# A change to a kernel

A Trainium2 kernel in Tile. Each change is traced through the code before it is run; then its result is given, and at the end why.

## The inputs

The reference program's inputs, by name, type and shape:

~~~text
x: float32 [16, 256, 256]
ctx_1024: float32 [16, 256, 256]
mask_BxS2_bk1: bool [16, 256]
L0_attn_A: float32 [64, 64]
L0_attn_Bm: float32 [256, 64]
L0_attn_W_imp: float32 [256, 64]
L0_attn_W_router: float32 [64, 256]
L0_attn_compress: float32 [64, 256, 128]
L0_attn_K: float32 [8192, 128]
L0_attn_V: float32 [8192, 256]
L0_xattn_Wq: float32 [256, 1024]
L0_xattn_Wkv: float32 [256, 2048]
L0_xattn_Wo: float32 [1024, 256]
L0_xattn_bo: float32 [256]
L0_ffn_controller: float32 [256, 32, 4]
L0_ffn_f1: float32 [256, 32, 4, 32]
L0_ffn_bias: float32 [32, 4, 32]
L0_ffn_f2: float32 [32, 4, 32, 256]
~~~

## The kernel

This version passes the check below. Parts that the changes do not touch are left out, as marked.

~~~python
# ... lines 1 to 4 stand in the diff
from concourse._compat import with_exitstack
F32 = mybir.dt.float32
FR = mybir.dt.float32r
BF = mybir.dt.bfloat16
U32 = mybir.dt.uint32
U8 = mybir.dt.uint8
AF = mybir.ActivationFunctionType
ALU = mybir.AluOpType
AX = mybir.AxisListType
PSUM = bass.MemoryType.PSUM
DRAM = bass.MemoryType.DRAM
B, S, D, T = 16, 256, 256, 4096
NT = T // 128
R, NC, NK, SD = 128, 64, 8192, 64
H, DH = 16, 64
E5 = 148.4131591025766
EM5 = 0.006737946999085467
@with_exitstack
def decoder(ctx, tc, x, xT, cT, mT, AT, BmT, WiT, WrT, comp, KT, V, Wq, Wkv, Wo, bo,
            ctl, f1, fb, f2, ident, tie, bd4, out):
    nc = tc.nc
    vec, act, pool, pe, sp = nc.vector, nc.scalar, nc.gpsimd, nc.tensor, nc.sync
    def mm3(ps, lh, ll, rh, rl, start, stop):
        pe.matmul(ps, lh, rh, start=start, stop=False)
        pe.matmul(ps, lh, rl, start=False, stop=False)
        pe.matmul(ps, ll, rh, start=False, stop=stop)
    cst = ctx.enter_context(tc.tile_pool(name="cst", bufs=1))
    dr = ctx.enter_context(tc.tile_pool(name="dr", bufs=1, space=DRAM))
    idt = cst.tile([128, 128], F32, name="idt")
    sp.dma_start(idt, ident)
    mhalf = cst.tile([128, 1], F32, name="mhalf")
# ... lines 36 to 46 stand in the diff
    itd = dr.tile([128, 128, D], F32, name="itd")
    def layernorm(dst, y, sm):
        st = sm.tile([128, 6], F32, name="ln_st", tag="ln_st")
        vec.bn_stats(st, y)
        mv = sm.tile([128, 2], F32, name="ln_mv", tag="ln_mv")
        vec.bn_aggr(mv, st)
        rs = sm.tile([128, 1], F32, name="ln_rs", tag="ln_rs")
        pool.tensor_scalar(rs, mv[:, 1:2], 1e-5, None, ALU.add)
        pool.tensor_tensor(rs, rs, mhalf, ALU.pow)
        vec.tensor_scalar(dst, y, mv[:, 0:1], rs, ALU.subtract, ALU.mult)
    def routing():
        with tc.tile_pool(name="cmp", bufs=1) as cp, ExitStack() as es:
            p1 = es.enter_context(tc.tile_pool(name="p1", bufs=1))
            pw = es.enter_context(tc.tile_pool(name="p1w", bufs=2))
            ps_c = es.enter_context(tc.tile_pool(name="ps_c", bufs=2, space=PSUM))
            ps_r = es.enter_context(tc.tile_pool(name="ps_r", bufs=2, space=PSUM))
            ps_a = es.enter_context(tc.tile_pool(name="ps_a", bufs=1, space=PSUM))
            xh = p1.tile([128, 2, T], FR, name="xh")
            xl = p1.tile([128, 2, T], FR, name="xl")
            wr = p1.tile([128, 2, 128], FR, name="wr")
            wrf = p1.tile([128, 2, 64], F32, name="wrf")
            sp.dma_start(wrf, WrT.rearrange("(c p) n -> p c n", p=128))
            Tk = p1.tile([64, 128], F32, name="T1")
            sp.dma_start(Tk[:, 0:64], AT)
            sp.dma_start(Tk[:, 64:128], AT)
            bmt = p1.tile([64, 256], F32, name="bmt")
            sp.dma_start(bmt, BmT)
            wit = p1.tile([64, 256], F32, name="wit")
            sp.dma_start(wit, WiT)
            for g in range(8):
                xf = pw.tile([128, 2, 512], F32, name="xf")
                sp.dma_start(xf, xT[:, g * 512:(g + 1) * 512].rearrange("(c p) t -> p c t", p=128))
                act.copy(xh[:, :, g * 512:(g + 1) * 512], xf)
                vec.tensor_tensor(xl[:, :, g * 512:(g + 1) * 512], xf, xh[:, :, g * 512:(g + 1) * 512], ALU.subtract)
            act.copy(wr[:, :, 0:64], wrf)
            vec.tensor_tensor(wr[:, :, 64:128], wrf, wr[:, :, 0:64], ALU.subtract)
            ch, cl = [], []
            for c in range(8):
                cf = cp.tile([128, 2048], F32, name="cf", bufs=2)
                sp.dma_start(cf, comp[:, c * 2048:(c + 1) * 2048])
                h_ = cp.tile([128, 2048], FR, name="ch", bufs=3)
                l_ = cp.tile([128, 2048], FR, name="cl", bufs=3)
                ch.append((cf, h_))
                cl.append(l_)
            def split_comp(c):
                cf, h_ = ch[c]
                act.copy(h_, cf)
                vec.tensor_tensor(cl[c], cf, h_, ALU.subtract)
            def powers(Tm, nm):
                st = p1.tile([128, 16, 64], F32, name=f"st{nm}")
                vec.tensor_copy(st[0:64, 0, :], idt[0:64, 0:64])
                vec.tensor_copy(st[64:128, 0, :], idt[64:128, 64:128])
                m = 1
                while m < 16:
                    ps = ps_c.tile([128, 512], F32, name="chain", tag="chain")
                    pe.matmul(ps[:, 0:m * 64], Tm, st[0:64, 0:m, :].rearrange("p k e -> p (k e)"), start=True, stop=True)
                    vec.tensor_copy(st[:, m:2 * m, :].rearrange("p k e -> p (k e)"), ps[:, 0:m * 64])
                    ps2 = ps_c.tile([128, 512], F32, name="chain", tag="chain")
                    pe.matmul(ps2[0:64, 0:128], st[0:64, m, :], Tm, start=True, stop=True)
# ... lines 106 to 109 left out
                return st, Tm
# ... lines 111 to 113 left out
            for dc in range(2):
                for hf in range(2):
# ... lines 116 to 119 left out
                    act.copy(W2[:, dc, hf * 8:hf * 8 + 8, 0:64], psv)
                    vec.tensor_tensor(W2[:, dc, hf * 8:hf * 8 + 8, 64:128], psv, W2[:, dc, hf * 8:hf * 8 + 8, 0:64], ALU.subtract)
            vps = ps_a.tile([128, 256], F32, name="vps")
            n = 0
            for i in range(16):
                for dc in range(2):
                    for src in (xh, xl):
# ... lines 127 to 142 left out
            for dc in range(2):
                vec.tensor_copy(hpm[:, dc, 0:976:65], hpp[:, dc, :])
                vec.tensor_tensor(hpm[:, dc, 32:1008:65], hpp[:, dc, :], hpm[:, dc, 0:976:65], ALU.subtract)
            ips = ps_a.tile([64, 256], F32, name="ips")
            n = 0
            for b in range(B):
                for dc in range(2):
                    for src in (xh, xl):
# ... lines 151 to 154 left out
            act.copy(il, ips[32:48, :])
            lg = p1.tile([16, 256], F32, name="lg")
            vec.tensor_tensor(lg, ips[0:16, :], il, ALU.add)
            nm = p1.tile([16, 1], F32, name="nm")
            vec.tensor_reduce(nm, lg, AX.X, ALU.max)
            vec.tensor_scalar(nm, nm, -1.0, None, ALU.mult)
            ss = p1.tile([16, 1], F32, name="ss")
            act.activation(il, lg, AF.Exp, bias=nm, accum_out=ss)
            vec.reciprocal(ss, ss)
            vec.tensor_scalar(il, il, ss, None, ALU.mult)
# ... lines 165 to 168 left out
            for g in range(NT // 4):
                rp = ps_r.tile([128, 4, 2, 64], F32, name="rp")
                for k in range(4):
                    t = g * 4 + k
                    n = 0
                    for dc in range(2):
                        for src in (xh, xl):
# ... lines 176 to 178 left out
                vec.tensor_reduce(er[:, g * 4:g * 4 + 4, :], rp.rearrange("p k a n -> p k n a"), AX.X, ALU.add)
            mx = p1.tile([128, NT], F32, name="mx")
            vec.tensor_reduce(mx, er, AX.X, ALU.max)
            vec.tensor_tensor(er, er, mx.unsqueeze(2).broadcast_to([128, NT, 64]), ALU.subtract)
            ed = p1.tile([128, NT, 2, 64], F32, name="ed")
            for a in range(2):
                act.activation(ed[:, :, a, :], er, AF.Exp)
            vec.tensor_reduce(mx, ed[:, :, 0, :], AX.X, ALU.add)
            vec.reciprocal(mx, mx)
            rI = p1.tile([128, 2, 16], F32, name="rI")
            vec.tensor_tensor(rI, tps, mx.rearrange("p (b h) -> p h b", h=2), ALU.mult)
            nps = ps_a.tile([128, 64], F32, name="nps", tag="hps")
            for b in range(B):
                for hf in range(2):
                    pe.matmul(nps[:, b:b + 1], ed[:, b * 2 + hf].rearrange("p a n -> p (a n)"),
                              rI[:, hf, b:b + 1], start=(hf == 0), stop=(hf == 1))
            nw = p1.tile([128, 16], F32, name="nw")
            vec.tensor_copy(nw, nps[:, 0:16])
            on = p1.tile([64, 128], F32, name="on")
            pool.memset(on, 1.0)
            sps = ps_a.tile([128, 64], F32, name="sps", tag="vps")
            pe.matmul(sps[:, 0:16], on, nw[0:64, :], start=True, stop=True)
            rn = p1.tile([128, 16], F32, name="rn")
            vec.tensor_scalar(rn, sps[:, 0:16], 1e-8, None, ALU.add)
            vec.reciprocal(rn, rn)
            vec.tensor_tensor(nw, nw, rn, ALU.mult)
            w2 = cp.tile([128, 64], FR, name="w2")
            pool.memset(w2.bitcast(F32), 0.0)
            for g in range(2):
                r = slice(g * 64, g * 64 + 64)
                vec.tensor_copy(w2[r, g * 16:g * 16 + 16], nw[r, :])
                vec.tensor_tensor(w2[r, 32 + g * 16:48 + g * 16], nw[r, :], w2[r, g * 16:g * 16 + 16], ALU.subtract)
            for hl, src in enumerate((xh, xl)):
                for dc in range(2):
                    sp.dma_start(xsp[:, hl, dc, :], src.bitcast(F32)[:, dc, :])
            es.close()
            with tc.tile_pool(name="ps_s", bufs=4, space=PSUM) as ps_s, tc.tile_pool(name="so", bufs=2) as sop:
                for c in range(8):
                    split_comp(c)
                    so = sop.tile([64, 2048], F32, name="so")
                    for k in range(4):
                        ps = ps_s.tile([64, 512], F32, name="scp")
                        pe.matmul(ps, w2, ch[c][1][:, k * 512:(k + 1) * 512], start=True, stop=False)
                        pe.matmul(ps, w2, cl[c][:, k * 512:(k + 1) * 512], start=False, stop=True)
                        if k % 2 == 0:
                            act.copy(so[:, k * 512:(k + 1) * 512], ps)
                        else:
                            vec.tensor_copy(so[:, k * 512:(k + 1) * 512], ps)
                    sp.dma_start(scd.rearrange("l c b p r -> (l c b) p r")[:, c * 16:(c + 1) * 16, :],
                                 so.rearrange("q (p r) -> q p r", r=128))
    def layer_a():
        with ExitStack() as es:
            ent = lambda **k: es.enter_context(tc.tile_pool(**k))
            kp = ent(name="a_k", bufs=1, side="right")
            KTh = kp.tile([128, NK], FR, name="KTh")
            KTl = kp.tile([128, NK], FR, name="KTl")
            wqh = kp.tile([128, 2, 1024], FR, name="wqh")
            wql = kp.tile([128, 2, 1024], FR, name="wql")
            with tc.tile_pool(name="a_l", bufs=2) as lp:
                for c in range(4):
                    kf = lp.tile([128, 2048], F32, name="kf")
                    sl = slice(c * 2048, c * 2048 + 2048)
# ... lines 241 to 247 stand in the diff
            sm = ent(name="a_sm", bufs=3)
            psS = ent(name="psS", bufs=2, space=PSUM)
            psP = ent(name="psP", bufs=4, space=PSUM)
            def stage_split(hdst, ldst, src_f):
                act.copy(hdst, src_f)
# ... lines 253 to 263 stand in the diff
                sp.dma_start(f, Wq[dc * 128:(dc + 1) * 128, o:o + 512])
# ... lines 265 to 277 stand in the diff
                for dc in range(2):
# ... lines 279 to 322 stand in the diff
                sch = tp.tile([128, 2, 128], FR, name="sch")
                scl = tp.tile([128, 2, 128], FR, name="scl")
                stage_split(sch, scl, sc[:, 0])
                ps = psP.tile([128, 512], F32, name="pj")
                for dc in range(2):
# ... lines 328 to 404 stand in the diff
            cb = ent(name="b_c", bufs=1)
            lp = ent(name="b_l", bufs=2)
# ... lines 407 to 427 stand in the diff
            vec.tensor_tensor(ctl_, fv, cth, ALU.subtract)
            bob = cb.tile([128, D], F32, name="bob")
            sp.dma_start(bob, bo.rearrange("(a d) -> a d", a=1).broadcast_to([128, D]))
            tieb = cb.tile([128, 32], F32, name="tieb")
            sp.dma_start(tieb, tie.rearrange("(a d) -> a d", a=1).broadcast_to([128, 32]))
            mu = cb.tile([128, 2, 16], U8, name="mu")
            sp.dma_start(mu, mT.rearrange("(c p) b -> p c b", p=128))
            ub = cb.tile([128, 2, 16], F32, name="ub")
            vec.tensor_copy(ub, mu)
            vec.tensor_scalar(ub, ub, E5 - EM5, EM5, ALU.mult, ALU.add)
            vts = []
            for k in range(2):
                vh = cb.tile([128, 2, H, 128], FR, name=f"vh{k}")
# ... lines 441 to 506 stand in the diff
                    sp.dma_start(x2d[b][ts_, :], y)
                    hl = op.tile([128, 2, D], FR, name="hl")
                    act.copy(hl[:, 0, :], y)
                    pool.tensor_tensor(hl[:, 1, :], y, hl[:, 0, :], ALU.subtract)
                    sp.dma_start(x2s[b][ts_], hl.bitcast(F32))
                    pt = psO.tile([128, 512], F32, name="po")
                    for dc in range(2):
                        pe.transpose(pt[:, dc * 128:(dc + 1) * 128], y[:, dc * 128:(dc + 1) * 128], idt)
                    ptv = pt[:, 0:256].rearrange("p (c t) -> p c t", c=2)
                    act.copy(x2T[0][:, :, ts_], ptv)
                    vec.tensor_tensor(x2T[1][:, :, ts_], ptv, x2T[0][:, :, ts_], ALU.subtract)
# ... lines 518 to 530 stand in the diff
            cf = ent(name="f_c", bufs=1)
            dp = ent(name="f_d", bufs=2)
            wk = ent(name="f_w", bufs=2)
            sm = ent(name="f_sm", bufs=3)
            psD = ent(name="psD", bufs=2, space=PSUM)
            psI = ent(name="psI", bufs=2, space=PSUM)
            psN = ent(name="psN", bufs=2, space=PSUM)
            psT = ent(name="psT", bufs=2, space=PSUM)
            m4 = cf.tile([128, 4], F32, name="m4")
            sp.dma_start(m4, bd4)
            fbt = cf.tile([128, 32], F32, name="fbt")
            sp.dma_start(fbt, fb)
            pn = cf.tile([128, NT, 128], BF, name="pn")
            for b in range(B):
                pm = wk.tile([128, 256], F32, name="pm")
                sp.dma_start(pm, pmd[b])
                for tt in range(2):
                    ps = psT.tile([128, 512], F32, name="pt")
                    pe.transpose(ps[:, 0:128], pm[:, tt * 128:(tt + 1) * 128], idt)
                    act.copy(pn[:, b * 2 + tt, :], ps[:, 0:128])
            for hf in range(2):
                dsp = dp.tile([128, 2, 64, 128], F32, name="dsp")
                for t in range(NT):
                    xs = wk.tile([128, 2, D], FR, name="xs", bufs=3)
                    sp.dma_start(xs.bitcast(F32), x2s[t // 2][(t % 2) * 128:(t % 2) * 128 + 128])
                    bdt = wk.tile([128, 4, 64], FR, name="bdt")
                    vec.tensor_tensor(bdt, pn[:, t, hf * 64:hf * 64 + 64].unsqueeze(1).broadcast_to([128, 4, 64]),
                                      m4.unsqueeze(2).broadcast_to([128, 4, 64]), ALU.mult)
                    ps = psD.tile([128, 2, 256], F32, name="pd")
                    for dc in range(2):
                        for hl in range(2):
                            pe.matmul(ps[:, dc, :], xs[:, hl, dc * 128:(dc + 1) * 128], bdt.rearrange("p g e -> p (g e)"),
                                      start=(hl == 0), stop=(hl == 1))
                    src = ps.rearrange("p c (g e) -> p c e g", g=4)
                    if t % 2 == 0:
                        act.copy(dsp[:, :, :, t * 4:t * 4 + 4], src)
                    else:
                        vec.tensor_copy(dsp[:, :, :, t * 4:t * 4 + 4], src)
                for k in range(16):
                    kb = hf * 16 + k
                    f1t = wk.tile([128, 2, 128], F32, name="f1t", bufs=3)
                    sp.dma_start(f1t, f1[:, kb * 128:(kb + 1) * 128].rearrange("(c p) n -> p c n", p=128))
                    f2f = wk.tile([128, D], F32, name="f2f", bufs=3)
                    sp.dma_start(f2f, f2[kb * 128:(kb + 1) * 128, :])
                    f2h = wk.tile([128, D], FR, name="f2h")
                    f2l = wk.tile([128, D], FR, name="f2l")
                    act.copy(f2h, f2f)
                    pool.tensor_tensor(f2l, f2f, f2h, ALU.subtract)
                    ps = psI.tile([128, 128], F32, name="pi")
                    for e in range(4):
                        for dc in range(2):
                            pe.matmul(ps[e * 32:(e + 1) * 32, :], f1t[:, dc, e * 32:(e + 1) * 32],
                                      dsp[:, dc, k * 4 + e, :], start=(dc == 0), stop=(dc == 1),
                                      tile_position=(0, e * 32))
# ... lines 585 to 589 left out
                    pool.tensor_tensor(il, inn, ih, ALU.subtract)
                    bh = wk.tile([128, 4, 128], FR, name="bh")
                    bl = wk.tile([128, 4, 128], FR, name="bl")
                    for eng, dst, src in ((vec, bh, ih), (pool, bl, il)):
                        eng.tensor_tensor(dst, src.unsqueeze(1).broadcast_to([128, 4, 128]),
                                          m4.unsqueeze(2).broadcast_to([128, 4, 128]), ALU.mult)
                    it = wk.tile([128, 4, D], F32, name="it")
                    for e2 in range(2):
                        pq = psN.tile([128, 2, 256], F32, name="pn")
                        for e in range(2):
                            mm3(pq[:, e, :], bh[:, e2 * 2 + e, :], bl[:, e2 * 2 + e, :], f2h, f2l, True, True)
                        if e2 == 0:
                            act.copy(it[:, 0:2, :], pq)
# ... lines 603 to 605 left out
            for t in range(NT):
                pm = wk.tile([128, 128], F32, name="pm2", bufs=3)
                sp.dma_start(pm, pmd[t // 2][:, (t % 2) * 128:(t % 2) * 128 + 128])
                ii = wk.tile([128, 4, D], F32, name="ii", bufs=3)
                sp.dma_start(ii, itd[t * 4:(t + 1) * 4].rearrange("g e d -> e g d"))
                x2 = wk.tile([128, D], F32, name="x2", bufs=3)
# ... lines 612 to 616 left out
                y = wk.tile([128, D], F32, name="y", bufs=3)
                vec.tensor_tensor(y, ps[:, 0:256], x2, ALU.add)
                layernorm(y, y, sm)
# ... lines 620 to 624 left out
def kernel(x, ctx_1024, mask_BxS2_bk1, L0_attn_A, L0_attn_Bm, L0_attn_W_imp, L0_attn_W_router, L0_attn_compress,
           L0_attn_K, L0_attn_V, L0_xattn_Wq, L0_xattn_Wkv, L0_xattn_Wo, L0_xattn_bo, L0_ffn_controller,
           L0_ffn_f1, L0_ffn_bias, L0_ffn_f2):
    import numpy as np
    import concourse.bacc as bacc
    from concourse.bass_utils import run_bass_kernel_spmd
    a = lambda v: np.asarray(v)
    x2 = a(x).reshape(T, D)
    host = {
        "x": x2,
        "xT": x2.T,
        "cT": a(ctx_1024).reshape(T, D).T,
# ... lines 637 to 646 left out
        "Wo": a(L0_xattn_Wo),
        "bo": a(L0_xattn_bo),
        "ctl": a(L0_ffn_controller).reshape(D, 128),
        "f1": a(L0_ffn_f1).reshape(D, 4096),
        "fb": a(L0_ffn_bias).reshape(32, 128).T,
        "f2": a(L0_ffn_f2).reshape(4096, D),
# ... lines 653 to 658 left out
    for name, v in host.items():
        v = np.ascontiguousarray(v)
        arrays[f"in_{name}_dram"] = v
        args.append(nc.dram_tensor(f"in_{name}_dram", v.shape, mybir.dt.from_np(v.dtype), kind="ExternalInput").ap())
    args.append(nc.dram_tensor("out_0_dram", (T, D), F32, kind="ExternalOutput").ap())
# ... lines 664 to 666 left out
    return r.results[0]["out_0_dram"].reshape(B, S, D)
~~~

## The check

Each version is built for the chip and then run in the instruction-level simulator with its race detector on. The run must end, and the outputs must be finite and agree with the reference within bounds. A version can fail by a data race, a semaphore race, a deadlock, NaN or inf, wrong values, a read of memory that it has not written, or a refusal by the build. The simulator fills memory that was never written with NaN and refuses most reads of bytes that still belong to an earlier tile. Tile gives a tile its slot at its first write; tiles of one tag take their slots in the order in which the code first writes them, while other ready work may be reordered; a deadlock over slots is found when the kernel is built.

## Change 1, to the kernel above

~~~diff
--- before.py
+++ after.py
@@ -1,4 +1,5 @@
 from contextlib import ExitStack
+from functools import partial
 import concourse.bass as bass
 import concourse.tile as tile
 from concourse import mybir
@@ -36,11 +37,13 @@
     pool.memset(mhalf, -0.5)
     xsp = dr.tile([128, 2, 2, T], F32, name="xsp")
     scd = dr.tile([2, 2, B, 128, 128], F32, name="scd")
-    wks = dr.tile([2, 128, 2, 2048], F32, name="wks")
+    wks = dr.tile([128, 2, 2, 2048], F32, name="wks")
     x1d = [dr.tile([256, D], F32, name=f"x1d{b}") for b in range(B)]
-    qsd = [dr.tile([2, 64, H, S], F32, name=f"qsd{b}") for b in range(B)]
-    ksd = [dr.tile([2, 64, H, 512], F32, name=f"ksd{p}") for p in range(B // 2)]
+    qsd = [dr.tile([2, 8, 128, S], F32, name=f"qsd{b}") for b in range(B)]
+    ksd = [dr.tile([2, 8, 128, 512], F32, name=f"ksd{p}") for p in range(B // 2)]
     vsd = [dr.tile([2, 512, 1024], F32, name=f"vsd{p}") for p in range(B // 2)]
+    zd = [dr.tile([2048], F32, name=f"zd{m}") for m in range(2 * B)]
+    rd = [dr.tile([2048], F32, name=f"rd{m}") for m in range(2 * B)]
     x2d = [dr.tile([256, D], F32, name=f"x2d{b}") for b in range(B)]
     x2s = [dr.tile([256, 2, D], F32, name=f"x2s{b}") for b in range(B)]
     pmd = [dr.tile([128, 256], F32, name=f"pmd{b}") for b in range(B)]
@@ -241,7 +244,7 @@
                     sp.dma_start(kf, KT[:, sl])
                     act.copy(KTh[:, sl], kf)
                     vec.tensor_tensor(KTl[:, sl], kf, KTh[:, sl], ALU.subtract)
-            sp_ = ent(name="a_s", bufs=2)
+            ssp = ent(name="a_s", bufs=2)
             wp = ent(name="a_w", bufs=2)
             gp = ent(name="a_g", bufs=8)
             tp = ent(name="a_t", bufs=1)
@@ -253,11 +256,10 @@
                 pool.tensor_tensor(ldst, src_f, hdst, ALU.subtract)
             def evac_split(ps):
                 f = tp.tile([128, 512], F32, name="sf", bufs=2)
-                h_ = tp.tile([128, 512], FR, name="sh", bufs=2)
-                l_ = tp.tile([128, 512], FR, name="sl", bufs=2)
+                t = tp.tile([128, 2, 512], FR, name="st", bufs=2)
                 act.copy(f, ps)
-                stage_split(h_, l_, f)
-                return h_, l_
+                stage_split(t[:, 0, :], t[:, 1, :], f)
+                return t.bitcast(F32)
             for c in range(4):
                 f = tp.tile([128, 512], F32, name="sf", bufs=2)
                 dc, o = c // 2, (c % 2) * 512
@@ -265,13 +267,12 @@
                 stage_split(wqh[:, dc, o:o + 512], wql[:, dc, o:o + 512], f)
             for c in range(8):
                 f = tp.tile([128, 512], F32, name="sf", bufs=2)
-                h_ = tp.tile([128, 512], FR, name="sh", bufs=2)
-                l_ = tp.tile([128, 512], FR, name="sl", bufs=2)
+                t = tp.tile([128, 2, 512], FR, name="st", bufs=2)
                 dc, o = c // 4, (c % 4) * 512
                 sp.dma_start(f, Wkv[dc * 128:(dc + 1) * 128, o:o + 512])
-                stage_split(h_, l_, f)
-                sp.dma_start(wks[0, :, dc, o:o + 512], h_.bitcast(F32))
-                sp.dma_start(wks[1, :, dc, o:o + 512], l_.bitcast(F32))
+                stage_split(t[:, 0, :], t[:, 1, :], f)
+                sp.dma_start(wks[:, :, dc, o:o + 512], t.bitcast(F32))
+            cts = [None]
             def load_pair(p):
                 cth = tp.tile([128, 2, 512], FR, name="cth")
                 ctl_ = tp.tile([128, 2, 512], FR, name="ctl")
@@ -279,44 +280,35 @@
                     f = tp.tile([128, 512], F32, name="sf", bufs=2)
                     sp.dma_start(f, cT[dc * 128:(dc + 1) * 128, p * 512:(p + 1) * 512])
                     stage_split(cth[:, dc, :], ctl_[:, dc, :], f)
-                return cth, ctl_
-            def kv_units(p, cts):
-                cth, ctl_ = cts
-                units = []
-                def k_unit(c):
-                    w = wp.tile([128, 2, 2, 128], FR, name="kw")
+                cts[0] = cth, ctl_
+            def k_unit(p, c):
+                cth, ctl_ = cts[0]
+                w = wp.tile([128, 2, 2, 128], FR, name="kw")
+                sp.dma_start(w.bitcast(F32), wks[:, :, :, c * 128:(c + 1) * 128])
+                ps = psP.tile([128, 512], F32, name="pj")
+                for dc in range(2):
+                    mm3(ps, w[:, 0, dc, :], w[:, 1, dc, :], cth[:, dc, :], ctl_[:, dc, :], dc == 0, dc == 1)
+                sp.dma_start(ksd[p][:, c].rearrange("l q s -> q l s"), evac_split(ps))
+            def v_unit(p, c):
+                cth, ctl_ = cts[0]
+                w = wp.tile([128, 2, 2, 256], FR, name="vw")
+                sp.dma_start(w.bitcast(F32), wks[:, :, :, 1024 + c * 256:1280 + c * 256])
+                for tt in range(2):
+                    ps = psP.tile([128, 512], F32, name="pj")
+                    for k in range(2):
+                        tk = slice(tt * 256 + k * 128, tt * 256 + k * 128 + 128)
+                        for dc in range(2):
+                            mm3(ps[:, k * 256:(k + 1) * 256], cth[:, dc, tk], ctl_[:, dc, tk],
+                                w[:, 0, dc, :], w[:, 1, dc, :], dc == 0, dc == 1)
+                    t = evac_split(ps).rearrange("q l (k n) -> q l k n", k=2)
                     for hl in range(2):
-                        sp.dma_start(w.bitcast(F32)[:, hl], wks[hl, :, :, c * 128:(c + 1) * 128])
-                    ps = psP.tile([128, 512], F32, name="pj")
-                    for dc in range(2):
-                        mm3(ps, w[:, 0, dc, :], w[:, 1, dc, :], cth[:, dc, :], ctl_[:, dc, :], dc == 0, dc == 1)
-                    for hl, t in enumerate(evac_split(ps)):
-                        for hp in range(2):
-                            sp.dma_start(ksd[p][hl, :, 2 * c + hp, :], t.bitcast(F32)[hp * 64:(hp + 1) * 64, :])
-                def v_unit(c):
-                    w = wp.tile([128, 2, 2, 256], FR, name="vw")
-                    for hl in range(2):
-                        sp.dma_start(w.bitcast(F32)[:, hl], wks[hl, :, :, 1024 + c * 256:1280 + c * 256])
-                    for tt in range(2):
-                        ps = psP.tile([128, 512], F32, name="pj")
-                        for k in range(2):
-                            tk = slice(tt * 256 + k * 128, tt * 256 + k * 128 + 128)
-                            for dc in range(2):
-                                mm3(ps[:, k * 256:(k + 1) * 256], cth[:, dc, tk], ctl_[:, dc, tk],
-                                    w[:, 0, dc, :], w[:, 1, dc, :], dc == 0, dc == 1)
-                        for hl, t in enumerate(evac_split(ps)):
-                            sp.dma_start(
-                                vsd[p][hl, tt * 256:(tt + 1) * 256, c * 256:(c + 1) * 256].rearrange("(k q) n -> q k n", q=128),
-                                t.bitcast(F32).rearrange("q (k n) -> q k n", k=2))
-                for c in range(8):
-                    units.append(lambda c=c: k_unit(c))
-                    if c % 2:
-                        units.append(lambda c=c: v_unit(c // 2))
-                return units
+                        sp.dma_start(
+                            vsd[p][hl, tt * 256:(tt + 1) * 256, c * 256:(c + 1) * 256].rearrange("(k q) n -> q k n", q=128),
+                            t[:, hl])
             def make_q(b):
                 xb = tp.tile([128, 2, 2, 256], FR, name="xb")
                 sp.dma_start(xb.bitcast(F32), xsp[:, :, :, b * 256:(b + 1) * 256])
-                sc = tp.tile([128, 512], F32, name="sf", bufs=2).rearrange("p (l c r) -> p l c r", l=2, c=2)
+                sc = tp.tile([128, 512], F32, name="sc").rearrange("p (l c r) -> p l c r", l=2, c=2)
                 for hl in range(2):
                     sp.dma_start(sc[:, hl], scd[hl, :, b].rearrange("c p r -> p c r"))
                 pool.tensor_tensor(sc[:, 0], sc[:, 0], sc[:, 1], ALU.add)
@@ -328,77 +320,102 @@
                     mm3(ps[:, 0:256], sch[:, dc, :], scl[:, dc, :], xb[:, 0, dc, :], xb[:, 1, dc, :], dc == 0, dc == 1)
                 qh = tp.tile([128, 256], FR, name="qh", bufs=2)
                 ql = tp.tile([128, 256], FR, name="ql", bufs=2)
-                qf = tp.tile([128, 512], F32, name="sf", bufs=2)[:, 0:256]
-                act.copy(qf, ps[:, 0:256])
-                stage_split(qh, ql, qf)
-                return qh, ql
+                qf = sc[:, 1]
+                act.copy(qf, ps[:, 0:256].rearrange("p (c r) -> p c r", c=2))
+                stage_split(qh.rearrange("p (c r) -> p c r", c=2), ql.rearrange("p (c r) -> p c r", c=2), qf)
+                qs[b] = qh, ql
             sqr = 1.0 / (float(R) ** 0.5)
-            def retrieve(b, tt, q, x1T):
-                qh, ql = q
-                tk = slice(tt * 128, tt * 128 + 128)
-                xn = tp.tile([128, D], F32, name="xn", bufs=2)
-                sp.dma_start(xn, x[b * 256 + tt * 128:b * 256 + tt * 128 + 128, :])
-                s = sp_.tile([128, NK], F32, name="s")
-                for c in range(NK // 1024):
-                    ps = psS.tile([128, 1024], F32, name="ss")
-                    for k in range(2):
-                        o = slice(c * 1024 + k * 512, c * 1024 + k * 512 + 512)
-                        mm3(ps[:, k * 512:(k + 1) * 512], qh[:, tk], ql[:, tk], KTh[:, o], KTl[:, o], True, True)
-                    act.copy(s[:, c * 1024:(c + 1) * 1024], ps)
+            qs, s_, x1T, g_, y_ = {}, {}, {}, {}, {}
+            def score_chunk(n, c):
+                qh, ql = qs[n // 2]
+                tk = slice((n % 2) * 128, (n % 2) * 128 + 128)
+                if c == 0:
+                    s_[n] = ssp.tile([128, NK], F32, name="s")
+                ps = psS.tile([128, 1024], F32, name="ss")
+                for k in range(2):
+                    o = slice(c * 1024 + k * 512, c * 1024 + k * 512 + 512)
+                    mm3(ps[:, k * 512:(k + 1) * 512], qh[:, tk], ql[:, tk], KTh[:, o], KTl[:, o], True, True)
+                act.copy(s_[n][:, c * 1024:(c + 1) * 1024], ps)
+            def topk(n):
+                s = s_.pop(n)
                 m8 = sm.tile([128, 8], F32, name="m8")
                 i8 = sm.tile([128, 8], U32, name="i8")
                 vec.max(m8, s)
-                vec.max_index(i8, m8, s)
                 nm = sm.tile([128, 1], F32, name="nm")
                 vec.tensor_scalar(nm, m8[:, 0:1], -sqr, None, ALU.mult)
+                vec.max_index(i8, m8, s)
                 w = sm.tile([128, 8], F32, name="w")
                 sw = sm.tile([128, 1], F32, name="sw")
                 act.activation(w, m8, AF.Exp, bias=nm, scale=sqr, accum_out=sw)
                 vec.reciprocal(sw, sw)
                 vec.tensor_scalar(w, w, sw, None, ALU.mult)
-                y = tp.tile([128, D], F32, name="y", bufs=2)
+                gs = []
                 for k in range(8):
                     g = gp.tile([128, D], F32, name="g")
                     pool.indirect_dma_start(out=g, out_offset=None, in_=V,
                                             in_offset=bass.IndirectOffsetOnAxis(ap=i8[:, k:k + 1], axis=0))
-                    act.activation(g, g, AF.Copy, scale=w[:, k:k + 1])
-                    pool.tensor_tensor(y, xn if k == 0 else y, g, ALU.add)
+                    gs.append(g)
+                g_[n] = gs, w
+            def combine(n):
+                gs, w = g_.pop(n)
+                y = tp.tile([128, D], F32, name="y", bufs=2)
+                sp.dma_start(y, x[n * 128:n * 128 + 128, :])
+                for k in range(8):
+                    act.activation(gs[k], gs[k], AF.Copy, scale=w[:, k:k + 1])
+                    pool.tensor_tensor(y, y, gs[k], ALU.add)
                 layernorm(y, y, sm)
-                sp.dma_start(x1d[b][tt * 128:(tt + 1) * 128, :], y)
+                y_[n] = y
+            def finish(n):
+                b, tt = n // 2, n % 2
+                tk = slice(tt * 128, tt * 128 + 128)
+                y = y_.pop(n)
+                sp.dma_start(x1d[b][tk, :], y)
+                if tt == 0:
+                    x1T[b] = [tp.tile([128, 2, 256], FR, name="x1Th"), tp.tile([128, 2, 256], FR, name="x1Tl")]
                 ps = psP.tile([128, 512], F32, name="pj")
                 for dc in range(2):
                     pe.transpose(ps[:, dc * 128:(dc + 1) * 128], y[:, dc * 128:(dc + 1) * 128], idt)
-                f = tp.tile([128, 2, 128], F32, name="x1f", bufs=2)
+                f = tp.tile([128, 2, 128], F32, name="x1f")
                 act.copy(f, ps[:, 0:256].rearrange("p (c t) -> p c t", c=2))
-                stage_split(x1T[0][:, :, tk], x1T[1][:, :, tk], f)
-            def q_unit(b, x1T, c):
+                stage_split(x1T[b][0][:, :, tk], x1T[b][1][:, :, tk], f)
+            def q_unit(b, c):
                 ps = psP.tile([128, 512], F32, name="pj")
+                xh, xl = x1T[b]
                 for k in range(2):
                     m = slice((2 * c + k) * 128, (2 * c + k) * 128 + 128)
                     for dc in range(2):
                         mm3(ps[:, k * 256:(k + 1) * 256], wqh[:, dc, m], wql[:, dc, m],
-                            x1T[0][:, dc, :], x1T[1][:, dc, :], dc == 0, dc == 1)
-                for hl, t in enumerate(evac_split(ps)):
-                    for hp in range(2):
-                        sp.dma_start(
-                            qsd[b][hl, :].rearrange("d (c hp) s -> hp d c s", hp=2)[hp, :, 2 * c:2 * c + 2, :],
-                            t.bitcast(F32)[hp * 64:(hp + 1) * 64, :].rearrange("d (c s) -> d c s", c=2))
-            q = make_q(0)
-            units = []
-            for b in range(B):
-                if b % 2 == 0:
-                    units = kv_units(b // 2, load_pair(b // 2))
-                x1T = [tp.tile([128, 2, 256], FR, name="x1Th"), tp.tile([128, 2, 256], FR, name="x1Tl")]
-                qn = None
-                for tt in range(2):
-                    retrieve(b, tt, q, x1T)
-                    if tt == 0 and b + 1 < B:
-                        qn = make_q(b + 1)
-                    for u in units[(b % 2) * 6 + tt * 3:(b % 2) * 6 + tt * 3 + 3]:
-                        u()
-                for c in range(4):
-                    q_unit(b, x1T, c)
-                q = qn
+                            xh[:, dc, :], xl[:, dc, :], dc == 0, dc == 1)
+                t = evac_split(ps).rearrange("q l (c s) -> q l c s", c=2)
+                for hl in range(2):
+                    sp.dma_start(qsd[b][hl, 2 * c:2 * c + 2].rearrange("c q s -> q c s"), t[:, hl])
+            make_q(0)
+            for c in range(8):
+                score_chunk(0, c)
+            N = 2 * B
+            for n in range(N + 4):
+                fill = []
+                if n < N:
+                    topk(n)
+                    if n % 4 == 0:
+                        load_pair(n // 4)
+                    p, r = n // 4, n % 4
+                    fill += [partial(k_unit, p, 2 * r), partial(k_unit, p, 2 * r + 1), partial(v_unit, p, r)]
+                    if n % 2 == 0 and n // 2 + 1 < B:
+                        fill.insert(0, partial(make_q, n // 2 + 1))
+                if 0 <= n - 2 < N:
+                    fill.insert(0, partial(finish, n - 2))
+                if n >= 4:
+                    fill += [partial(q_unit, (n - 4) // 2, (n % 2) * 2 + k) for k in range(2)]
+                for c in range(8):
+                    if n + 1 < N:
+                        score_chunk(n + 1, c)
+                    if fill:
+                        fill.pop(0)()
+                    if c == 4 and 0 <= n - 1 < N:
+                        combine(n - 1)
+                while fill:
+                    fill.pop(0)()
     def layer_b():
         with ExitStack() as es:
             ent = lambda **k: es.enter_context(tc.tile_pool(**k))
@@ -407,21 +424,20 @@
             ep = ent(name="b_e", bufs=3)
             op = ent(name="b_o", bufs=2)
             sm = ent(name="b_sm", bufs=3)
-            psE = ent(name="psE", bufs=3, space=PSUM)
+            psE = ent(name="psE", bufs=4, space=PSUM)
             psA = ent(name="psA", bufs=2, space=PSUM)
             psO = ent(name="psO", bufs=2, space=PSUM)
             woh = cb.tile([128, 8, 256], FR, name="woh")
             wol = cb.tile([128, 8, 256], FR, name="wol")
-            for c in range(4):
-                f = ep.tile([128, 512], F32, name="e")
-                sp.dma_start(f.rearrange("p (c n) -> p c n", c=2),
-                             Wo[c * 256:(c + 1) * 256, :].rearrange("(c p) n -> p c n", p=128))
-                fv = f.rearrange("p (c n) -> p c n", c=2)
-                act.copy(woh[:, 2 * c:2 * c + 2, :], fv)
-                vec.tensor_tensor(wol[:, 2 * c:2 * c + 2, :], fv, woh[:, 2 * c:2 * c + 2, :], ALU.subtract)
+            for c in range(2):
+                f = ep.tile([128, 1024], F32, name="e", bufs=2)
+                fv = f.rearrange("p (c n) -> p c n", c=4)
+                sp.dma_start(fv, Wo[c * 512:(c + 1) * 512, :].rearrange("(c p) n -> p c n", p=128))
+                act.copy(woh[:, 4 * c:4 * c + 4, :], fv)
+                vec.tensor_tensor(wol[:, 4 * c:4 * c + 4, :], fv, woh[:, 4 * c:4 * c + 4, :], ALU.subtract)
             cth = cb.tile([128, 2, 128], FR, name="cth")
             ctl_ = cb.tile([128, 2, 128], FR, name="ctl")
-            f = ep.tile([128, 512], F32, name="e")
+            f = ep.tile([128, 1024], F32, name="e", bufs=2)
             fv = f[:, 0:256].rearrange("p (c n) -> p c n", c=2)
             sp.dma_start(fv, ctl.rearrange("(c p) n -> p c n", p=128))
             act.copy(cth, fv)
@@ -441,66 +457,97 @@
                 vl = cb.tile([128, 2, 1024], FR, name=f"vl{k}")
                 pool.memset(vh.bitcast(F32)[:, :, :, 64:128], 1.0)
                 vts.append((vh, vl))
-            for b in range(B):
+            qk, uz_, o_, x1_ = {}, {}, {}, {}
+            def load_half(m):
+                b, g = m // 2, m % 2
                 p, o = b // 2, (b % 2) * 256
+                q1 = lp.tile([128, 4, 2, 256], FR, name="q1")
+                k1 = lp.tile([128, 4, 2, 256], FR, name="k1")
+                k2 = lp.tile([128, 4, 256], FR, name="k2")
+                cs = slice(g * 4, g * 4 + 4)
+                for half in range(2):
+                    hs = slice(half * 64, half * 64 + 64)
+                    for hp in range(2):
+                        sp.dma_start(q1.bitcast(F32)[hs, :, hp, :],
+                                     qsd[b][half ^ hp, cs, hp * 64:hp * 64 + 64, :].rearrange("c d s -> d c s"))
+                        sp.dma_start(k1.bitcast(F32)[hs, :, hp, :],
+                                     ksd[p][0, cs, hp * 64:hp * 64 + 64, o:o + 256].rearrange("c d s -> d c s"))
+                sp.dma_start(k2.bitcast(F32), ksd[p][1, cs, :, o:o + 256].rearrange("c q s -> q c s"))
+                qk[m] = q1, k1, k2
+                if g == 0:
+                    vh, vl = vts[b % 2]
+                    for jc in range(2):
+                        sp.dma_start(vh.bitcast(F32)[:, jc, :, 0:64],
+                                     vsd[p][0, o + jc * 128:o + jc * 128 + 128, :].rearrange("j (h e) -> j h e", e=64))
+                    sp.dma_start(vl.bitcast(F32), vsd[p][1, o:o + 256, :].rearrange("(c j) n -> j c n", j=128))
+                    x1 = op.tile([128, 2, D], F32, name="x1")
+                    sp.dma_start(x1, x1d[b].rearrange("(c p) d -> p c d", p=128))
+                    pool.tensor_tensor(x1, x1, bob.unsqueeze(1).broadcast_to([128, 2, D]), ALU.add)
+                    x1_[b] = x1
+            def scores(m, pr):
+                b = m // 2
+                q1, k1, k2 = qk[m]
+                e = ep.tile([128, 1024], F32, name="e", bufs=2)
+                for jc in range(2):
+                    j = slice(jc * 128, jc * 128 + 128)
+                    ps = psE.tile([128, 512], F32, name="sps")
+                    for hp in range(2):
+                        w = ps[:, hp * 256:(hp + 1) * 256]
+                        hs = slice(hp * 64, hp * 64 + 64)
+                        pe.matmul(w, k1[:, pr, hp, j], q1[:, pr, hp, :], start=True, stop=False)
+                        pe.matmul(w, k2[hs, pr, j], q1[hs, pr, hp, :], start=False, stop=True)
+                    w = e[:, jc * 512:(jc + 1) * 512]
+                    act.activation(w, ps, AF.Exp, scale=DH ** -0.5)
+                    vec.tensor_scalar(w, w, ub[:, jc, b:b + 1], EM5, ALU.min, ALU.max)
+                eh = ep.tile([128, 1024], FR, name="eh")
+                vec.tensor_copy(eh, e)
+                el = ep.tile([128, 1024], FR, name="el")
+                pool.tensor_tensor(el, e, eh, ALU.subtract)
+                return eh, el
+            def weigh(m, pr, eh, el):
+                b = m // 2
                 vh, vl = vts[b % 2]
-                for jc in range(2):
-                    sp.dma_start(vh.bitcast(F32)[:, jc, :, 0:64],
-                                 vsd[p][0, o + jc * 128:o + jc * 128 + 128, :].rearrange("j (h e) -> j h e", e=64))
-                sp.dma_start(vl.bitcast(F32), vsd[p][1, o:o + 256, :].rearrange("(c j) n -> j c n", j=128))
-                x1 = op.tile([128, 2, D], F32, name="x1")
-                sp.dma_start(x1, x1d[b].rearrange("(c p) d -> p c d", p=128))
-                pool.tensor_tensor(x1, x1, bob.unsqueeze(1).broadcast_to([128, 2, D]), ALU.add)
-                oh = op.tile([128, 8, 256], FR, name="oh")
-                ol = op.tile([128, 8, 256], FR, name="ol")
-                for g in range(4):
-                    q1 = lp.tile([128, 4, 256], FR, name="q1")
-                    k1 = lp.tile([128, 4, 256], FR, name="k1")
-                    k2 = lp.tile([64, 4, 256], FR, name="k2")
-                    hs = slice(g * 4, g * 4 + 4)
-                    sp.dma_start(q1.bitcast(F32), qsd[b][:, :, hs, :].rearrange("l d h s -> (l d) h s"))
-                    sp.dma_start(k1.bitcast(F32)[0:64], ksd[p][0, :, hs, o:o + 256])
-                    sp.dma_start(k1.bitcast(F32)[64:128], ksd[p][0, :, hs, o:o + 256])
-                    sp.dma_start(k2.bitcast(F32), ksd[p][1, :, hs, o:o + 256])
-                    for pr in range(2):
-                        av = psA.tile([128, 2, 256], F32, name="av")
-                        for k in range(2):
-                            hl, h = pr * 2 + k, g * 4 + pr * 2 + k
-                            sps = psE.tile([128, 512], F32, name="sps")
-                            for jc in range(2):
-                                j = slice(jc * 128, jc * 128 + 128)
-                                w = sps[:, jc * 256:(jc + 1) * 256]
-                                pe.matmul(w, k1[:, hl, j], q1[:, hl, :], start=True, stop=False)
-                                pe.matmul(w, k2[:, hl, j], q1[0:64, hl, :], start=False, stop=True)
-                            e = ep.tile([128, 512], F32, name="e")
-                            act.activation(e, sps, AF.Exp, scale=DH ** -0.5)
-                            for jc in range(2):
-                                w = e[:, jc * 256:(jc + 1) * 256]
-                                vec.tensor_scalar(w, w, ub[:, jc, b:b + 1], EM5, ALU.min, ALU.max)
-                            eh = ep.tile([128, 512], FR, name="eh")
-                            vec.tensor_copy(eh, e)
-                            el = ep.tile([128, 512], FR, name="el")
-                            pool.tensor_tensor(el, e, eh, ALU.subtract)
-                            for jc in range(2):
-                                js = slice(jc * 256, jc * 256 + 256)
-                                pe.matmul(av[:, k, :], vh[:, jc, h, :], eh[:, js], start=(jc == 0), stop=False)
-                                pe.matmul(av[0:64, k, :], vl[:, jc, h * 64:h * 64 + 64], eh[:, js],
-                                          start=False, stop=False)
-                                pe.matmul(av[:, k, :], vh[:, jc, h, :], el[:, js], start=False, stop=(jc == 1))
-                        rz = ep.tile([64, 2, 256], F32, name="rz")
-                        vec.reciprocal(rz, av[64:128, :, :])
-                        of = ep.tile([128, 256], F32, name="of")
-                        for k in range(2):
-                            vec.tensor_tensor(of[k * 64:(k + 1) * 64, :], av[0:64, k, :], rz[:, k, :], ALU.mult)
-                        c = g * 2 + pr
-                        act.copy(oh[:, c, :], of)
-                        vec.tensor_tensor(ol[:, c, :], of, oh[:, c, :], ALU.subtract)
-                x2T = [op.tile([128, 2, 256], FR, name="x2Th"), op.tile([128, 2, 256], FR, name="x2Tl")]
+                if pr == 0:
+                    uz_[m] = op.tile([128, 4, 512], F32, name="uz")
+                av = psA.tile([128, 512], F32, name="av")
+                for hp in range(2):
+                    h = (m % 2) * 8 + pr * 2 + hp
+                    w = slice(hp * 256, hp * 256 + 256)
+                    for jc in range(2):
+                        js = slice(jc * 512 + hp * 256, jc * 512 + hp * 256 + 256)
+                        pe.matmul(av[:, w], vh[:, jc, h, :], eh[:, js], start=(jc == 0), stop=False)
+                        pe.matmul(av[0:64, w], vl[:, jc, h * 64:h * 64 + 64], eh[:, js], start=False, stop=False)
+                        pe.matmul(av[:, w], vh[:, jc, h, :], el[:, js], start=False, stop=(jc == 1))
+                act.copy(uz_[m][:, pr, :], av)
+                if pr == 3:
+                    sp.dma_start(zd[m].rearrange("(a n) -> a n", a=1), uz_[m][64:65].rearrange("p c n -> p (c n)"))
+                    z = sm.tile([128, 16], F32, name="z")
+                    sp.dma_start(z, zd[m].rearrange("(p n) -> p n", p=128))
+                    vec.reciprocal(z, z)
+                    sp.dma_start(rd[m].rearrange("(p n) -> p n", p=128), z)
+            def norm(m):
+                rz = op.tile([64, 4, 512], F32, name="rz", bufs=1)
+                sp.dma_start(rz.rearrange("p c n -> p (c n)"), rd[m].rearrange("(a n) -> a n", a=1).broadcast_to([64, 2048]))
+                uz = uz_.pop(m)
+                oh = op.tile([128, 4, 256], FR, name="oh", bufs=3)
+                ol = op.tile([128, 4, 256], FR, name="ol", bufs=3)
+                of = op.tile([128, 4, 256], F32, name="of", bufs=1)
+                for hp in range(2):
+                    w = slice(hp * 256, hp * 256 + 256)
+                    vec.tensor_tensor(of[hp * 64:(hp + 1) * 64], uz[0:64, :, w], rz[:, :, w], ALU.mult)
+                act.copy(oh, of)
+                pool.tensor_tensor(ol, of, oh, ALU.subtract)
+                o_[m] = oh, ol
+            def tail(b):
+                x1 = x1_.pop(b)
+                halves = [o_.pop(2 * b), o_.pop(2 * b + 1)]
+                x2T = [op.tile([128, 2, 256], FR, name="x2Th", bufs=1), op.tile([128, 2, 256], FR, name="x2Tl", bufs=1)]
                 for qt in range(2):
                     ts_ = slice(qt * 128, qt * 128 + 128)
                     ps = psO.tile([128, 512], F32, name="po")
                     for c in range(8):
-                        mm3(ps[:, 0:256], oh[:, c, ts_], ol[:, c, ts_], woh[:, c, :], wol[:, c, :], c == 0, c == 7)
+                        oh, ol = halves[c // 4]
+                        mm3(ps[:, 0:256], oh[:, c % 4, ts_], ol[:, c % 4, ts_], woh[:, c, :], wol[:, c, :], c == 0, c == 7)
                     y = op.tile([128, D], F32, name="y")
                     vec.tensor_tensor(y, ps[:, 0:256], x1[:, qt, :], ALU.add)
                     layernorm(y, y, sm)
@@ -518,13 +565,28 @@
                 ps = psO.tile([128, 512], F32, name="po")
                 for dc in range(2):
                     mm3(ps[:, 0:256], cth[:, dc, :], ctl_[:, dc, :], x2T[0][:, dc, :], x2T[1][:, dc, :], dc == 0, dc == 1)
-                lg = op.tile([128, 8, 32], F32, name="lg")
+                lg = op.tile([128, 8, 32], F32, name="lg", bufs=1)
                 vec.tensor_tensor(lg, ps[:, 0:256].rearrange("p (g t) -> p g t", t=32),
                                   tieb.unsqueeze(1).broadcast_to([128, 8, 32]), ALU.add)
                 gm = sm.tile([128, 8], F32, name="gm")
                 vec.tensor_reduce(gm, lg, AX.X, ALU.max)
                 vec.tensor_tensor(lg, lg, gm.unsqueeze(2).broadcast_to([128, 8, 32]), ALU.is_equal)
                 sp.dma_start(pmd[b], lg.rearrange("p g t -> p (g t)"))
+            M = 2 * B
+            pend = []
+            load_half(0)
+            for m in range(M + 2):
+                if m + 1 < M:
+                    load_half(m + 1)
+                for pr in range(4):
+                    if m < M:
+                        pend.append((m, pr) + scores(m, pr))
+                    if len(pend) > 2 or (m >= M and pend):
+                        weigh(*pend.pop(0))
+                    if pr == 2 and 0 <= m - 1 < M:
+                        norm(m - 1)
+                    if pr == 0 and m >= 3 and m % 2 == 1:
+                        tail((m - 3) // 2)
     def layer_f():
         with ExitStack() as es:
             ent = lambda **k: es.enter_context(tc.tile_pool(**k))
~~~

### Trace

1. Hunks in order.
- Import of `partial`.
- DRAM: `wks` is [128,2,2,2048]; `qsd`/`ksd` are indexed by head pair; new `zd`, `rd` of [2048].
- `sp_` becomes `ssp`; `evac_split` uses one tile `st`; the Wkv split writes `wks` in one DMA.
- `load_pair`, `k_unit`, `v_unit` share `cts`; `make_q` uses its own `sc`.
- Layer a is pipelined: `topk`, `combine`, `finish`, `q_unit` over n. Tags: `g` 8, `y` 2, `x1f` 1, `x1Th/x1Tl` 1, `pj` 4, `ss` 2.
- Layer b: psE 4; `e` is 1024 wide; Wo loads in two parts; `load_half`, `scores`, `weigh`, `norm`, `tail` in a new loop over m.

2. DRAM layouts. The write `wks[:, :, dc, o:o + 512]` is [128,2,512], matching `t`. The read for `kw` is [128,2,2,128] with order l, dc, matching `w[:, 0, dc, :]`. `ksd[p][:, c]` as "q l s" is [128,2,512], with q = hp*64+d. `qsd[b][hl, 2*c:2*c+2]` as "q c s" matches `t[:, hl]` of [128,2,256]; k selects row block 2c+k. `v_unit` keeps the old vsd addresses. Shapes and indices agree.

3. `make_q`: `qf = sc[:, 1]` overwrites the low half after `sc[:, 0] += sc[:, 1]` has read it. That is a tracked WAR on one tile. `qh` viewed as (c r) keeps column order. At n=0 `make_q(1)` runs in fill and score chunks for tile 2 start at n=1. At n=2 `make_q(2)` takes the slot of `qs[0]`, last read by tile 1's chunks at n=0. Last: n=28 makes 15, used for tile 30 at n=29. Closed.

4. Scores in layer a. `score_chunk(n+1, 0)` takes the second `s`; s(n-1) was last read by `topk(n-1)`. `ss` is two banks times 2, `pj` four banks: 8 banks. `cts` is replaced at n=4,8,..., after the previous `while fill` has drained all units of the old pair.

5. Do gathers deadlock? At n=1 `topk(1)` wants 8 `g` slots while g(0) waits for `combine(0)`, which comes later in code at c==4. The gather into g(1)[0] has no slot and is not ready. `combine(0)` needs g(0), `w(0)` (3 bufs), a `y` slot and x. None comes from `topk(1)`, so this ready work goes ahead and frees slots one by one. Closed under the stated reordering.

6. `x1T` with one slot. `finish(2b)` is at n=2b+2, `finish(2b+1)` at 2b+3, `q_unit(b, 0..1)` at 2b+4, `q_unit(b, 2..3)` at 2b+5. But `finish(2b+2)` stands at n=2b+4, before those readers. With b=0: at n=4 `finish(2)` fills `x1f`, and its `stage_split` waits for x1T[0]. At n=5 `finish(3)` transposes into a `pj` and waits for `x1f`. Can `q_unit(0, 2)` and `q_unit(0, 3)` still run? They read x1T[0], wqh/wql, and need `pj`, `sf`, `st`. One `pj` is held by `finish(3)`; three circulate through the k, v and q units. `st`/`sf` are not held by the stalled finishes. Slots come from free ones, so q_unit(0,3) completes, x1T frees, and finish(2) then finish(3) proceed. A strictly rotating slot would be different: k, k, v take three and the next v would need the held one. That is not the described allocation. Remaining risk noted.

7. `y`: `combine(n-1)` at c==4 of iteration n, `finish(n-2)` popped at c==0. y(n-2) is released by its transposes and its DMA, neither blocked by `x1T`. Last trips: n=33 `finish(31)`, n=34 `q_unit(15, 0..1)`, n=35 `q_unit(15, 2..3)`. All x1T and qsd pieces are produced.

8. Layer a SBUF bytes: kp 81920, ssp 65536, wp 12288, gp 8192, tp 39936, sm 768, cst 544; total 209184, below 212992 (the Trainium skill, SBUF: about 208 KiB usable).

9. Layer b SBUF bytes: cb = 16384+2048+1024+128+32+128+49152 = 68896. lp = 2*(8192+8192+4096) = 40960. ep = 8192+12288+12288 = 32768. op: x1 4096, uz 16384, rz 8192, oh 12288, ol 12288, of 4096, x2T 4096, y 2048, hl 4096, lg 1024 = 68608. sm = 3*(32+32+32+64+32) = 576; cst 544. Total 212352, against about 212,800: about 450 bytes to spare. PSUM 4+2+2 = 8 banks.

10. Score algebra. q1 on rows of `half`, plane hp, is `qsd[half ^ hp]`: hp=0 gives hi/lo, hp=1 gives lo/hi. k1 has K-hi in both halves, so matmul one gives kh·qh+kh·ql. k2 rows hs hold K-lo of head hp, and q1[hs, pr, hp] has half=hp, thus hi. Both operands start at the same partition (0 or 64). Correct.

11. Do the half-row matmuls collide in a bank? Trainium skill (PSUM) warns about two row tiles writing one bank. In order: full, rows 0-63, full (hp=1), rows 64-127, then the next jc in another bank. The same-bank order is kept, and a 128-row matmul lies between the two half tiles and shares rows with each. The second `start=True` clears bits only after hp=0's group has ended; its data stays. Closed.

12. `weigh`: js = jc*512+hp*256 matches `e`'s jc block and hp half; h=(m%2)*8+pr*2+hp. Rows 64-127 of av are the ones-sum. `pend` holds at most 3, equal to `eh`/`el` bufs. (m-1,3) is weighed at iteration m, pr=1; `norm(m-1)` follows at pr=2, so `rd[m-1]` has been written in code order through the tracked z, zd, rd chain. z is [128,16] = 2048 values, read back flat as (pr, hp, s), the order of `uz_[m][64:65]`.

13. `norm`: both inputs start at partition 0, so the two-quadrant hang rule does not apply. Output may start at 64. `uz` has at most m-1 and m live. For m=3, `tail(0)` needs o_[0], o_[1], made at m=1 and m=2; o_[2] comes later at pr=2. Three slots suffice. Last: m=32 weighs the two pending and norms 31; m=33 runs `tail(15)`.

14. `x1` with 2 slots: `load_half(4)` at m=3 wants x1[0]'s slot before `tail(0)` in code. tail(0) needs nothing from x1[2], so it frees the slot. The vts rewrite for b=2 at m=3 comes after batch 0's last weigh at m=2, pr=1. The memset columns 64:128 are never overwritten. Closed.

15. Weighing: no certain fault is met. The riskiest access is `x1T` at one slot, written in `finish(2b+2)` before `q_unit(b)` in code; it closes because `q_unit` reads only `x1T[b]` and three `pj` slots stay free. Next comes layer b's margin of about 450 spare bytes. The forecast is that the version passes.

Verdict before the run: it passes the check (chance of passing: 76 in 100).

### Result

The version failed with a data race.

~~~text
PsumBankConflict: PSUM bank conflict (core 0): PE WRITE(sps_9757) and the earlier PE WRITE(sps_9757) both use PSUM bank 0, partitions 0-31, and nothing orders them: the earlier instruction is PE instruction #4014 and engine PE is only synchronized with PE instructions through #4009. PSUM collision: two Tensor Engine matmuls from different row tiles (stationary operands at SBUF partitions 0 and 64, tiling mode 64x128) write the same PSUM bank quadrant (partitions 0-127 and 0-127) without ordering. The PE array runs different row tiles of one tiling mode concurrently; on trn2 this is NRT error 1004 (PSUM_COLLISION) at 4 or more fp32 columns per matmul and silently wrong sums at 1-2 columns.
Prior Instruction I-9759 :  PE Matmult wait:S[DMAHW0_49]>=1264 out=[dt.float32@sps_9757_set:[[512, 128], [1, 256]]] in=[dt.float32r@q1_9726_set:[[2048, 64], [1, 256]], dt.float32r@k2_9728_set:[[1024, 64], [1, 128]]] start_tensor_calc=False stop_tensor_calc=True tile_size=(64, 128) tile_position=(0, 0) 
Current Instruction I-9761 :  PE Matmult out=[dt.float32@sps_9757_set+256:[[512, 128], [1, 256]]] in=[dt.float32r@q1_9726_set+131328:[[2048, 64], [1, 256]], dt.float32r@k2_9728_set+65536:[[1024, 64], [1, 128]]] start_tensor_calc=False stop_tensor_calc=True tile_size=(64, 128) tile_position=(64, 0)  update:S[PE_49]+=7
~~~

## Trying a fix

The message names two writes of one `sps` tile: I-9759, the `k2` matmul on rows 0-63, and I-9761, the one on rows 64-127, at offset 256, so `hp` 0 and 1 of one `jc` pass in `scores`. Both run in mode 64x128 and write partitions 0-127 of bank 0. PE is synchronized only through #4009, before #4014. The full matmul between them supplies no completion wait, so step 11 closed this wrongly; disjoint columns do not help within a bank. The change set it off with `k2[hs, pr, j]` and one `ps` for both heads. Tile adds only queue order between TensorE writes, so each row tile needs its own bank. Giving each `hp` its own `ps`, with `jc` as column half, does that without more PSUM; zero-padding `k2` would exceed the about 450 spare SBUF bytes. No other printed matmul pair has this slip.

~~~diff
--- before.py
+++ after.py
@@ -489,14 +489,16 @@
                 q1, k1, k2 = qk[m]
                 e = ep.tile([128, 1024], F32, name="e", bufs=2)
-                for jc in range(2):
-                    j = slice(jc * 128, jc * 128 + 128)
+                ev = e.rearrange("p (j h s) -> p h j s", j=2, h=2)
+                for hp in range(2):
+                    hs = slice(hp * 64, hp * 64 + 64)
                     ps = psE.tile([128, 512], F32, name="sps")
-                    for hp in range(2):
-                        w = ps[:, hp * 256:(hp + 1) * 256]
-                        hs = slice(hp * 64, hp * 64 + 64)
+                    for jc in range(2):
+                        j = slice(jc * 128, jc * 128 + 128)
+                        w = ps[:, jc * 256:(jc + 1) * 256]
                         pe.matmul(w, k1[:, pr, hp, j], q1[:, pr, hp, :], start=True, stop=False)
                         pe.matmul(w, k2[hs, pr, j], q1[hs, pr, hp, :], start=False, stop=True)
+                    act.activation(ev[:, hp], ps.rearrange("p (j s) -> p j s", j=2), AF.Exp, scale=DH ** -0.5)
+                for jc in range(2):
                     w = e[:, jc * 512:(jc + 1) * 512]
-                    act.activation(w, ps, AF.Exp, scale=DH ** -0.5)
                     vec.tensor_scalar(w, w, ub[:, jc, b:b + 1], EM5, ALU.min, ALU.max)
                 eh = ep.tile([128, 1024], FR, name="eh")
~~~

Each live `sps` bank now sees 64-row matmuls from one row tile only. A slot passes to the other head only after the activation has read it, and that read waits for its matmuls. `ev` keeps the layout of `e`, so the clamp and `weigh` stay valid. PSUM stays at 8 banks and SBUF at 212352 bytes. The new risk is the strided activation output; a fault later in layer b may also have been hidden. A pass is expected. Chance of passing: 85 in 100.

The patched version passed the check.

The run confirms that with one bank per head the reported race is gone, and shows no second fault; the patched version was not run on a chip. The patch cures the fault: no live `sps` tile takes both 64-row tiles any more. It gives up an overlap: the clamp of the first `jc` half now waits for both activations. The cause's "each row tile needs its own bank" is too strong: a real wait would also do.

## Why change 1 failed

The deciding rule is in the message and in the Trainium skill's PSUM page: different row tiles may not access one PSUM bank at the same time, and the ordering is left to software. In the earlier kernel `k2` was `[64, 4, 256]`, read with `q1[0:64, hl, :]`, so these score matmuls had one 64-row tile. Whether the intervening 128-row matmul would keep the pair apart on a chip was not run.

The trace in hindsight. Step 11 asked the right question, then closed on "a 128-row matmul lies between the two half tiles and shares rows with each". That a full-height matmul separates two row tiles was assumed. "The same-bank order is kept" is issue order on PE, and no wait was quoted for the pair. The printed facts were enough: `hs = slice(hp * 64, hp * 64 + 64)` selects the row tile while `ps[:, hp * 256:(hp + 1) * 256]` stays in one 2 KiB bank.

The remark in that step about `start=True` and the bits it clears concerned accumulation, a different matter. Step 15 then ranked `x1T` as riskiest and left this pair out. The byte totals, 209184 and 212352, recount correctly, as does the `pend` schedule in step 12.

To carry over. When a change puts stationary operands of fewer than 128 rows in different row tiles, such as at partitions 0 and 64 here, list the PSUM bank each one writes. Two row tiles of one tiling mode in one bank quadrant need real ordering or separate banks, and neither disjoint columns nor a full-height matmul between them satisfied this check.
